# A change to a kernel

A Trainium2 kernel in raw Bass. Each change is traced through the code before it is run; then its result is given, and at the end why.

## The inputs

From the reference program:

~~~python
kernel_name = 'mk_decoder_preln_d1_seqx_r2_e878f8'
~~~

The reference program's inputs, by name, type and shape:

~~~text
x: float32 [16, 224, 512]
ctx_768: float32 [16, 750, 384]
mask_BxS2_bf1: bool [16, 750]
L0_attn_W_in: float32 [3072, 512]
L0_attn_b_in: float32 [3072]
L0_attn_W_out: float32 [512, 1024]
L0_attn_b_out: float32 [512]
L0_xattn_Wq: float32 [512, 512]
L0_xattn_Wk: float32 [384, 512]
L0_xattn_Wv: float32 [384, 512]
L0_xattn_Wo: float32 [512, 512]
L0_ffn_router_w: float32 [8, 512]
L0_ffn_wg: float32 [8, 512, 2048]
L0_ffn_wu: float32 [8, 512, 2048]
L0_ffn_wd: float32 [8, 2048, 512]
~~~

## The kernel

This version passes the check below. Parts that the changes do not touch are left out, as marked.

~~~python
import concourse.bass as bass
from concourse import mybir
from contextlib import ExitStack
import numpy as np
F32 = mybir.dt.float32
F32R = mybir.dt.float32r
I32 = mybir.dt.int32
U32 = mybir.dt.uint32
ALU = mybir.AluOpType
ACT = mybir.ActivationFunctionType
AX = mybir.AxisListType
B, T, D = 16, 224, 512
N = B * T
P = 128
HT = T // 2
KD = D // P
EPS = 1e-5
SH, SD = 16, 64
SG = SH // 4
SV = SH * SD
# ... lines 21 to 32 left out
class Opening:
    def __init__(self, c, nc):
# ... lines 35 to 46 left out
        self.q_st = place("q_st", W, [P, XH, T], F32R)
# ... lines 48 to 63 left out
        self.ident = c.enter_context(nc.sbuf_tensor("ident", [P, P], F32))
        def sem(name):
            return c.enter_context(nc.semaphore(name))
# ... lines 67 to 71 left out
def self_attention(nc, x, ctx, cmask, w_in, b_in, w_out, b_out, w_q, w_k, w_v, router_w, cst, x1, x1n, obias, op):
    with ExitStack() as outer:
        def sb(stack, name, shape, dt=F32):
            return stack.enter_context(nc.sbuf_tensor(name, shape, dt))
        def sem(name):
            return outer.enter_context(nc.semaphore(name))
        ident, win_hi, win_lo = op.ident, op.win_hi, op.win_lo
        wout_hi = sb(outer, "wout_hi", [P, SV // P, D], F32R)
        wout_lo = sb(outer, "wout_lo", [P, SV // P, D], F32R)
        bias = sb(outer, "bias", [P, 24])
# ... lines 82 to 233 left out
        with ExitStack() as c:
# ... lines 235 to 242 left out
            mx = [sb(c, f"mx{i}", [HT, 2, 2]) for i in range(2)]
# ... lines 244 to 246 left out
            pj = c.enter_context(nc.psum_tensor("pj", [P, 512], F32))
            pv = [c.enter_context(nc.psum_tensor(f"pv{i}", [P, 512], F32)) for i in range(2)]
            psS = [c.enter_context(nc.psum_tensor(f"psS{i}", [P, 512], F32)) for i in range(2)]
            psT = [c.enter_context(nc.psum_tensor(f"psT{i}", [P, 512], F32)) for i in range(2)]
            psY = c.enter_context(nc.psum_tensor("psY", [P, 512], F32))
            xres_loaded, xres_ready, stored = sem("xres_loaded"), sem("xres_ready"), op.stored
            qk_full, qk_out, turned, rope, qk_ready = (sem(n) for n in ("qk_full", "qk_out", "turned", "rope", "qk_ready"))
            s_full, s_taken, p_ready, recip, pn_ready = (sem(n) for n in ("s_full", "s_taken", "p_ready", "recip", "pn_ready"))
            t_full, pt_ready, y_full, y_high, y_ready = (sem(n) for n in ("t_full", "pt_ready", "y_full", "y_high", "y_ready"))
            v_full, v_out, o_full, o_ready = (sem(n) for n in ("v_full", "v_out", "o_full", "o_ready"))
            normed, n_stored = sem("normed"), op.n_stored
            swapped = [sem(f"swapped{i}") for i in range(4)]
# ... lines 259 to 270 left out
            with nc.Block() as block:
                @block.sync
                def _(sp):
# ... lines 274 to 297 left out
                    def open_cross():
# ... lines 299 to 301 left out
                        sp.dma_start(op.mk8[:], cmask[0:1, :].to_broadcast((P, S2))).then_inc(op.m_loaded, 16)
                        sp.dma_start(op.rw[:], router_w).then_inc(op.rw_loaded, 16)
                        sp.dma_start(op.ctxt[:], ctx.rearrange("b (k p) d -> b p k d", p=KR)[0]).then_inc(op.c_loaded, 16)
# ... lines 305 to 330 left out
                def _(pe):
# ... lines 332 to 343 left out
                    def project_v(part, h, o):
                        rows, cols = slice(h * HT, (h + 1) * HT), slice(2 * SV + part * 512, 2 * SV + part * 512 + 512)
# ... lines 346 to 349 left out
                    def project_out(part, h, o):
                        rows = slice(h * HT, (h + 1) * HT)
# ... lines 352 to 356 left out
                    def scores(t, par):
                        pe.wait_ge(qk_ready, t + 1)
                        if not below(t, 1):
                            pe.wait_ge(s_taken, 2 * t)
                        hi, lo = qk_hi[par], qk_lo[par]
                        for h in range(2):
                            n, q, to = HT * (h + 1), slice(h * HT, h * HT + HT), h * HT
                            for a, b_ in ((hi, hi), (hi, lo), (lo, hi)):
                                for hd in range(2):
                                    rows = slice(hd * SD, hd * SD + SD)
# ... lines 367 to 459 left out
                def _(act):
                    def out_x(b, h, o):
                        act.wait_ge(x_turned, 2 * b + h + 1)
                        act.activation(xT_hi[:, :, h * HT:(h + 1) * HT],
                                       o[:, 0:KD * HT].rearrange("p (k c) -> p k c", k=KD), ACT.Copy).then_inc(x_high, 1)
                    def out_qk(t, u):
# ... lines 466 to 468 left out
                        for s in range(2):
                            act.activation(qk[u % 4][:, s, :], pj[:, s * T:(s + 1) * T], ACT.Identity,
                                           bias=bias[:, s * 8 + u:s * 8 + u + 1]).then_inc(qk_out, 1)
                    def out_v(n, part, h):
                        act.wait_ge(v_full, n + 1)
                        act.activation(v[:, h, part * 512:part * 512 + 512], pv[h][0:HT, :], ACT.Copy).then_inc(v_out, 1)
                    def exps(t, par):
                        for hd in range(2):
                            act.wait_ge(s_taken, 2 * t + hd + 1)
                            act.activation(pr[par][:, hd, 0:HT], pr[par][:, hd, 0:HT], ACT.Exp, bias=mx[par][:, hd, 0:1], scale=-1.0,
                                           accum_out=sums[par][:, hd, 0:1])
                            act.activation(pr[par][:, hd, HT:3 * HT], pr[par][:, hd, HT:3 * HT], ACT.Exp, bias=mx[par][:, hd, 1:2],
                                           scale=-1.0, accum_out=sums[par][:, hd, 1:2]).then_inc(p_ready, 1)
                    def out_p(t, par):
                        if not below(t, 2):
                            act.wait_ge(y_full, t - 1)
                        for hd in range(2):
                            act.wait_ge(t_full, 2 * t + hd + 1)
                            act.activation(pt[par][:, hd, :], psT[hd][0:HT, 0:3 * HT], ACT.Copy).then_inc(pt_ready, 1)
                    def high_y(t, u):
                        act.wait_ge(y_full, t + 1)
                        act.activation(yT_hi[:, u, :], psY[:, 0:T], ACT.Copy).then_inc(y_high, 1)
# ... lines 491 to 494 left out
                    def batch(b, first, last):
                        t = PAIRS * b
                        for u in range(PAIRS):
# ... lines 498 to 510 left out
                            if u == 4 and not last:
                                out_x(b + 1, 0, pv[0])
                                out_x(b + 1, 1, pj)
                            if u >= 6 and last:
                                high_w(u - 6)
                    def high_w(i):
                        act.wait_ge(op.w_loaded[i], 16)
                        act.activation((op.wq, op.wk, op.wv)[i][0][:], op.raws[i][:], ACT.Copy).then_inc(op.w_hi, 1)
# ... lines 519 to 524 left out
                def _(pool):
                    pool.wait_ge(const_loaded, 48)
                    def turn_at(t, u, n):
                        i = u % 4
                        pool.wait_ge(swapped[i], 64 * n + 64)
                        pool.tensor_tensor(qks[i][:], qks[i][:], cos[:].unsqueeze(1).to_broadcast((P, 2, T)), ALU.mult)
                        pool.tensor_tensor(qk[i][:], qk[i][:], ssin[:].unsqueeze(1).to_broadcast((P, 2, T)), ALU.mult).then_inc(turned, 1)
                    def add_bias(b):
                        pool.wait_ge(xres_loaded, 16 * b + 16)
                        pool.tensor_tensor(xres[:], xres[:], obias[:].unsqueeze(1).to_broadcast((HT, 2, D)), ALU.add).then_inc(xres_ready, 1)
# ... lines 535 to 546 left out
                    pool.memset(op.q_st[96:99, :, :].bitcast(F32), 1.0).then_inc(xres_ready, 1)
                    pool.wait_ge(xres_ready, B + 1)
                @block.vector
                def _(dve):
# ... lines 551 to 562 left out
                    def rotate(t, u):
                        i, par = u % 4, u % 2
                        dve.wait_ge(turned, t + 1)
                        dve.tensor_tensor(qk[i][:], qk[i][:], qks[i][:], ALU.add).then_inc(rope, 1)
# ... lines 567 to 572 left out
                    def mask_max(t, par):
# ... lines 574 to 577 left out
                        for hd in range(2):
                            for h in range(2):
                                n, to = HT * (h + 1), h * HT
                                m = dve.tensor_tensor_reduce(pr[par][:, hd, to:to + n], psS[hd][0:HT, to:to + n], mask[:, h, 0:n],
                                                             -SD ** -0.5, -NEG, ALU.add, ALU.min, mx[par][:, hd, h:h + 1])
                            m.then_inc(s_taken, 1)
# ... lines 584 to 594 left out
                    def residual(b, h):
                        dve.wait_ge(xres_ready, b + 1)
                        dve.wait_ge(o_full, 2 * b + h + 1)
                        dve.tensor_tensor(xres[:, h, :], pv[h][0:HT, :], xres[:, h, :], ALU.add).then_inc(o_ready, 1)
                    rotate(0, 0)
                    def batch(b, first, last):
                        t = PAIRS * b
                        for u in range(PAIRS):
# ... lines 603 to 617 left out
                            if u == 4 and not last:
                                low_x(b + 1, 0, pv[0])
                                low_x(b + 1, 1, pj)
# ... lines 621 to 649 left out
S2, C = 750, 384
KB = 6
KR = S2 // KB
CD = C // P
XH, XD = 16, 32
HALF = S2 // 2
KHALF = (slice(0, 374), slice(374, 750))
# ... lines 657 to 667 left out
BANKS = 3
class Bank:
    def __init__(self, at, b, per_batch):
        self.bank = at % BANKS
        self.n = at + b * per_batch
        self.before = at // BANKS + b * (per_batch // BANKS)
        self.after = self.before + 1
# ... lines 675 to 687 left out
def split_no(b, name):
    def among(names):
        return [n for n in names if n[0] in "XCQK"]
    if isinstance(b, int) and b == -1:
        return among(U_PRE).index(name)
    start = len(among(U_PRE))
    if isinstance(b, int) and b == B - 1:
# ... lines 695 to 700 stand in the diff
    with ExitStack() as outer:
        def sb(stack, name, shape, dt=F32):
            return stack.enter_context(nc.sbuf_tensor(name, shape, dt))
        def sem(name):
            return outer.enter_context(nc.semaphore(name))
        wq, wk, wv, wo, ident, rw = op.wq, op.wk, op.wv, op.wo, op.ident, op.rw
        rwT = sb(outer, "rwT", [P, KD, E])
        with ExitStack() as c:
            xt, xres, ctxt, q_st, mk8 = op.xt, op.xres, op.ctxt, op.q_st, op.mk8
            xT = [sb(c, f"x_xT{i}", [P, KD, T], F32R) for i in range(2)]
            cT = [sb(c, f"cT{i}", [P, CD, S2], F32R) for i in range(2)]
            qT = [sb(c, f"qT{i}", [P, KD, T], F32R) for i in range(2)]
            kT = [[sb(c, f"kT{p}{i}", [P, S2], F32R) for i in range(2)] for p in range(2)]
            k_st = [sb(c, f"k_st{i}", [P, S2], F32R) for i in range(8)]
            v = sb(c, "x_v", [KR, KB, D])
# ... lines 716 to 723 stand in the diff
            xr = sb(c, "x_xr", [HT, 2, D])
            xrT = [sb(c, "x_xrT0", [P, KD, HT]), op.xrT1]
            stats, mv, lnw = sb(c, "x_stats", [HT, 2, 6]), sb(c, "x_mv", [HT, 2, 2]), sb(c, "x_lnw", [HT, 8])
            pj = [c.enter_context(nc.psum_tensor(f"x_pj{i}", [P, 512], F32)) for i in range(BANKS)]
            psS = c.enter_context(nc.psum_tensor("x_psS", [P, 2, 512], F32))
            psE = [c.enter_context(nc.psum_tensor(f"x_psE{i}", [P, 512], F32)) for i in range(2)]
            psYZ = c.enter_context(nc.psum_tensor("x_psYZ", [P, 512], F32))
            psY, psZ = psYZ[:, 0:T], psYZ[:, T:2 * T]
            gate, filled, zeroed, stored, rw_turned, rw_out, wo_loaded = (
                sem("x_" + n) for n in ("gate", "filled", "zeroed", "stored", "rw_turned", "rw_out", "wo_loaded"))
# ... lines 734 to 739 stand in the diff
            newton = sem("x_newton")
            last_sum, last_out, last_added = (sem("x_" + n) for n in ("last_sum", "last_out", "last_added"))
            last_norm = sem("x_last_norm")
            pj_free = [sem(f"x_pj_free{i}") for i in range(BANKS)]
            k_placed = [sem(f"k_placed{j}") for j in range(4)]
            q_placed = [sem(f"q_placed{j}") for j in range(2)]
# ... lines 746 to 749 left out
            cv = ctx.rearrange("b (k p) d -> b p k d", p=KR)
# ... lines 751 to 764 left out
            with nc.Block() as block:
                @block.sync
                def _(sp):
                    def load_x(b, turned=None):
                        if turned is not None:
                            hold(sp, gate, pj_full, turned.n + 1)
                        sp.dma_start(xt[:], at(nv, b, "o p h d -> (o p) h d")).then_inc(x_loaded, 16)
                    def load_ctx(b):
# ... lines 773 to 775 left out
                        sp.dma_start(mk8[:], cmask[b:b + 1, :].to_broadcast((P, S2)) if isinstance(b, int)
                                     else cmask[bass.ds(b, 1), :].to_broadcast((P, S2))).then_inc(m_loaded, 16)
# ... lines 778 to 782 left out
                    def store(b, u):
                        hold(sp, gate, pj_free[u.bank], u.after)
# ... lines 785 to 788 left out
                    def place_k(t, b, g, units):
                        for u in units:
                            hold(sp, gate, pj_free[u.bank], u.after)
                        if g == 0:
                            hold(sp, gate, mask_step, 3 * b + 3)
                        if below(t, 1):
                            sp.wait_ge(zeroed, 1)
                        for j in range(4):
# ... lines 797 to 800 left out
                            slot, src = k_st[4 * (g % 2) + j], kT[g % 2]
                            rows = slice(32 * j, 32 * j + 32)
                            sp.dma_start(slot[0:32, :].bitcast(F32), src[0][rows, :].bitcast(F32)).then_inc(k_placed[j], 16)
                            sp.dma_start(slot[32:64, :].bitcast(F32), src[1][rows, :].bitcast(F32)).then_inc(k_placed[j], 16)
                            sp.dma_start(slot[64:96, :].bitcast(F32), src[0][rows, :].bitcast(F32)).then_inc(k_placed[j], 16)
                            if g < 2:
                                sp.dma_start(slot[96:97, :].bitcast(F32), mk[96:97, :]).then_inc(k_placed[j], 16)
                    def place_q(b, half, units):
                        for u in units:
                            hold(sp, gate, pj_free[u.bank], u.after)
                        if not below(b, 1):
                            hold(sp, gate, st_full, 48 * b - 24 + 24 * half)
                        for j in range(4):
                            rows = slice(32 * j, 32 * j + 32)
                            for s, p in enumerate((0, 0, 1)):
                                sp.dma_start(q_st[32 * s:32 * s + 32, 8 * half + j:8 * half + 8:4, :].bitcast(F32),
                                             qT[p][rows, 2 * half:2 * half + 2, :].bitcast(F32)).then_inc(q_placed[half], 16)
# ... lines 818 to 851 left out
                    sp.dma_start(ov[B - 1], xres[:]).then_inc(stored, 16)
                    sp.wait_ge(xr_ready, 2 * B - 1)
                    sp.wait_ge(last_norm, 1)
                    sp.dma_start(rv[B - 1], xr[:]).then_inc(xr_stored, 16)
                    hold(sp, gate, stored, 16 * B)
# ... lines 857 to 867 stand in the diff
                            n, out = 4 * t + j, ptsum[4 * (g % 2) + j]
                            pool.wait_ge(exp_done, 3 * n + 3)
                            pool.tensor_tensor(part[:], pt[j][:, 0, :], pt[j][:, 1, :], ALU.add).then_inc(parted, 1)
                            pool.wait_ge(parted, 2 * n + 1)
                            pool.tensor_tensor(part[:], part[:], pt[j][:, 2, :], ALU.add).then_inc(parted, 1)
# ... lines 873 to 875 left out
                            pool.tensor_tensor(out[:], part[:, 0:T], part[:, T:2 * T], ALU.add).then_inc(pt_summed, 1)
                            pool.wait_ge(pt_summed, n + 1)
                    def root(b, i):
# ... lines 879 to 886 left out
                        pool.tensor_scalar(a, a, -0.5, 1.5, ALU.mult, ALU.add).then_inc(newton, 1)
# ... lines 888 to 904 left out
                def _(pe):
                    def bank(u):
                        if not (isinstance(u.before, int) and u.before == 0):
                            pe.wait_ge(pj_free[u.bank], u.before)
                        return pj[u.bank]
                    def done(u):
                        pe.wait_ge(pj_free[u.bank], u.after)
                    def turn_x(u, b, h):
                        pe.wait_ge(x_loaded, 16 * b + 16)
                        o = bank(u)
                        for k in range(KD):
                            m = pe.transpose(o[:, k * HT:(k + 1) * HT], xt[:, h, k * P:(k + 1) * P], ident[0:HT, 0:HT])
                        m.then_inc(pj_full, 1)
                    def turn_ctx(u, b, k, s):
                        pe.wait_ge(c_loaded, 16 * b + 16)
                        o = bank(u)
                        for i in range(3):
                            m = pe.transpose(o[:, i * KR:(i + 1) * KR], ctxt[:, 3 * s + i, k * P:(k + 1) * P], ident[0:KR, 0:KR])
                        m.then_inc(pj_full, 1)
                    def project_q(u, i, *x_units):
# ... lines 925 to 930 left out
                        m.then_inc(pj_full, 1)
                    def project_k(u, g, s, *c_units):
                        for x in c_units:
                            done(x)
                        o, cols, rows = bank(u), slice(g * P, (g + 1) * P), KHALF[s]
                        for k in range(CD):
                            m = mm3(pe, o[:, 0:rows.stop - rows.start], (wk[0][:, k, cols], wk[1][:, k, cols]),
                                    (cT[0][:, k, rows], cT[1][:, k, rows]), k == 0, k == CD - 1)
                        m.then_inc(pj_full, 1)
                    def project_v(u, half, r):
                        o, rows, cols = bank(u), slice(r * KR, (r + 1) * KR), slice(half * 256, half * 256 + 256)
                        for k in range(CD):
                            m = mm3(pe, o[0:KR, 0:256], (cT[0][:, k, rows], cT[1][:, k, rows]), (wv[0][:, k, cols], wv[1][:, k, cols]),
                                    k == 0, k == CD - 1)
                        m.then_inc(pj_full, 1)
                    def project_out(u, b, h):
# ... lines 947 to 950 left out
                        m.then_inc(pj_full, 1)
                    def turn_rows(u, b, h, wait=True):
# ... lines 953 to 955 left out
                        for k in range(KD):
                            m = pe.transpose(o[:, k * HT:(k + 1) * HT], xr[:, h, k * P:(k + 1) * P], ident[0:HT, 0:HT])
                        m.then_inc(pj_full, 1)
                    def route(u, *n_units):
                        for x in n_units:
                            done(x)
                        o = bank(u)
                        for h in range(2):
                            for k in range(KD):
# ... lines 965 to 976 stand in the diff
                            pe.wait_ge(s_taken, n)
                        for s in range(2):
                            m = pe.matmul(psS[0:HT, s, 0:376], q_st[0:97, head, h * HT:(h + 1) * HT],
                                          k_st[4 * (g % 2) + j][0:97, SHALF[s]], start=True, stop=True)
                        m.then_inc(s_full, 1)
                    def shifted(t, g, j, units):
                        for i in units:
                            n = 12 * t + 3 * j + i
                            if not below(n, 2):
                                pe.wait_ge(exp_done, n - 1)
# ... lines 987 to 994 stand in the diff
                        if not below(t, 1):
                            pe.wait_ge(y_ready, t)
                        for r in range(KB):
                            for j in range(4):
                                head = 4 * g + j
                                m = pe.matmul(psY[32 * j:32 * j + 32, 0:T], v[:, r, head * XD:(head + 1) * XD],
                                              pt[j][:, r // 2, (r % 2) * T:(r % 2 + 1) * T], start=(r == 0), stop=(r == KB - 1))
                        m.then_inc(y_full, 1)
                    def totals(t, g):
# ... lines 1004 to 1008 left out
                        for j in range(4):
                            m = pe.matmul(psZ[32 * j:32 * j + 32, 0:T], ones[:], ptsum[4 * (g % 2) + j][:], start=True, stop=True)
                        m.then_inc(z_full, 1)
                    pe.wait_ge(op.rw_loaded, 16)
                    for k in range(KD):
                        m = pe.transpose(psYZ[:, k * E:(k + 1) * E], rw[:, k * P:(k + 1) * P], ident[0:E, 0:E])
# ... lines 1015 to 1027 left out
                    pe.wait_ge(zeroed, 1)
# ... lines 1029 to 1130 left out
                    def last_project(h, k):
                        m = pe.matmul(psS[0:HT, h, :], yT[:, k, h * HT:(h + 1) * HT], wo[:, k, :], start=(k == 0), stop=(k == KD - 1))
# ... lines 1133 to 1161 left out
                def _(act):
                    def full(u):
                        act.wait_ge(pj_full, u.n + 1)
                        return pj[u.bank]
                    def high_x(u, h):
                        o = full(u)
                        act.activation(xT[0][:, :, h * HT:(h + 1) * HT], o[:, 0:4 * HT].rearrange("p (k t) -> p k t", k=KD),
                                       ACT.Copy).then_inc(hi_done, 1)
                    def high_ctx(u, k, s):
                        o = full(u)
                        act.activation(cT[0][:, k, s * HALF:(s + 1) * HALF], o[:, 0:HALF], ACT.Copy).then_inc(hi_done, 1)
                    def high_q(u, b, i):
# ... lines 1174 to 1177 left out
                        o = full(u)
                        act.activation(qT[0][:, i, :], o[:, 0:T], ACT.Copy, scale=valid[:, 0:1]).then_inc(hi_done, 1)
                    def high_k(u, b, g, s):
                        if s == 0 and not below(4 * b + g, 2):
                            for j in range(4):
                                act.wait_ge(k_placed[j], placed(b, g - 2) if g > 1 else placed(b - 1, g + 2))
                        o, cols = full(u), KHALF[s]
                        act.activation(kT[g % 2][0][:, cols], o[:, 0:cols.stop - cols.start], ACT.Copy).then_inc(hi_done, 1)
# ... lines 1186 to 1196 stand in the diff
                                for j in range(4):
                                    act.wait_ge(k_placed[j], placed(b - 1, 1))
                            act.wait_ge(m_loaded, 16 * b + 16)
                            act.activation(mk[:], mk8[:], ACT.Copy).then_inc(mask_step, 1)
                        elif i == 1:
                            act.wait_ge(valid_done, b + 1)
                            act.wait_ge(mask_step, 3 * b + 1)
                            act.activation(mk[96:97, :], mk[96:97, :], ACT.Copy, scale=BIG, bias=-BIG).then_inc(mask_step, 1)
                        else:
                            act.wait_ge(mask_step, 3 * b + 2)
                            act.activation(mk[96:97, :], mk[96:97, :], ACT.Copy, scale=valid[96:97, :]).then_inc(mask_step, 1)
                    def normalise(b, halves=range(2)):
# ... lines 1209 to 1214 left out
                        for h in halves:
                            act.activation(xr[:, h, :], xres[:, h, :], ACT.Identity, bias=lnw[:, 6 + h:7 + h],
                                           scale=lnw[:, 2 + h:3 + h]).then_inc(xr_ready, 1)
                    def out_rows(u, h):
                        o = full(u)
                        act.activation(xrT[h][:], o[:, 0:4 * HT].rearrange("p (k t) -> p k t", k=KD), ACT.Copy).then_inc(pj_free[u.bank], 1)
                    def out_logits(u, b):
                        o = full(u)
                        dst = logits[:, 2 * b:2 * b + 2, :] if isinstance(b, int) else logits[:, bass.ds(2 * b, 2), :]
                        act.activation(dst, o[0:HT, 0:2 * E].rearrange("p (h e) -> p h e", h=2), ACT.Copy).then_inc(pj_free[u.bank], 1)
                    def exps(t, j, units):
# ... lines 1226 to 1228 left out
                        for i in units:
                            act.wait_ge(st_full, 3 * n + i + 1)
                            act.activation(pt[j][:, i, :], psE[(j + i) % 2][0:KR, 0:2 * T], ACT.Exp,
                                           scale=XD ** -0.5).then_inc(exp_done, 1)
# ... lines 1233 to 1235 left out
                    act.activation(rwT[:], psYZ[:, 0:KD * E].rearrange("p (k e) -> p k e", k=KD), ACT.Copy).then_inc(rw_out, 1)
# ... lines 1237 to 1249 left out
                    def body(b, first, last):
# ... lines 1251 to 1324 left out
                                elif g == 2 and not last:
                                    high_q(U("Q1"), b + 1, 1)
                                    high_ctx(U("C11"), 1, 1)
                        for g in range(4):
                            n, prev = t + g, not (first and g == 0)
# ... lines 1330 to 1341 stand in the diff
                        exps(n - 1, j, range(3))
                    for h in range(2):
                        out_rows(unit_of(B - 1, f"N{h}_14"), h)
                    out_logits(unit_of(B - 1, "L_14"), B - 2)
                    normalise(B - 1, [0])
# ... lines 1347 to 1349 left out
                def _(dve):
                    def any_key(b):
                        dve.wait_ge(mask_step, 3 * b + 1)
                        dve.tensor_reduce(valid[:], mk[:], AX.X, ALU.max).then_inc(valid_done, 1)
                    def hi_ready(b, name):
                        dve.wait_ge(hi_done, split_no(b, name) + 1)
                    def low_x(b, h):
# ... lines 1357 to 1359 left out
                        dve.tensor_tensor(xT[1][:, :, cols], pj[u.bank][:, 0:4 * HT].rearrange("p (k t) -> p k t", k=KD),
                                          xT[0][:, :, cols].bitcast(F32), ALU.subtract).then_inc(pj_free[u.bank], 1)
                    def low_ctx(b, k, s):
# ... lines 1363 to 1365 left out
                        dve.tensor_tensor(cT[1][:, k, cols], pj[u.bank][:, 0:HALF], cT[0][:, k, cols].bitcast(F32),
                                          ALU.subtract).then_inc(pj_free[u.bank], 1)
                    def low_q(b, i):
                        u = unit_of(b, f"Q{i}")
                        hi_ready(b, f"Q{i}")
                        dve.scalar_tensor_tensor(qT[1][:, i, :], pj[u.bank][:, 0:T], valid[:, 0:1], qT[0][:, i, :].bitcast(F32),
                                                 ALU.mult, ALU.subtract).then_inc(pj_free[u.bank], 1)
                    def low_k(b, g, s):
                        u, cols = unit_of(b, f"K{g}{s}"), KHALF[s]
                        hi_ready(b, f"K{g}{s}")
                        dve.tensor_tensor(kT[g % 2][1][:, cols], pj[u.bank][:, 0:cols.stop - cols.start],
# ... lines 1377 to 1388 stand in the diff
                        dve.reciprocal(rz[:, cols], psZ[:, cols]).then_inc(recip, 1)
                    def out_y(t, g, out=None):
                        dve.wait_ge(recip, 2 * t + 2)
                        if out is not None:
                            dve.wait_ge(pj_full, out.n + 1)
                        dve.tensor_tensor(yT[:, g, :], psY, rz[:], ALU.mult).then_inc(y_ready, 1)
                    def residual(u, b, h):
                        dve.wait_ge(xres_loaded, 16 * b + 16)
                        dve.wait_ge(pj_full, u.n + 1)
                        dve.tensor_tensor(xres[:, h, :], pj[u.bank][0:HT, :], xres[:, h, :], ALU.add).then_inc(pj_free[u.bank], 1)
                    def router_norm(b, part, units=None):
                        k = RLN_STEPS * b + (10 if isinstance(b, int) and b == B - 1 else 0)
                        a, y, w, shift = (lnw[:, 2 * i:2 * i + 2] for i in range(4))
                        if part == 0:
                            for h in range(2):
                                if units is None:
                                    dve.wait_ge(last_added, h + 1)
                                else:
                                    hold(dve, gate, pj_free[units[h].bank], units[h].after)
                                dve.bn_stats(stats[:, h, :], xres[:, h, :]).then_inc(rln, 1)
                        elif part == 1:
                            hold(dve, gate, rln, k + 2)
                            for h in range(2):
                                dve.bn_aggr(mv[:, h, :], stats[:, h:h + 1, :]).then_inc(rln, 1)
                            dve.wait_ge(rln, k + 4)
                            dve.tensor_scalar(w, mv[:, :, 1], EPS, None, ALU.add).then_inc(rln, 1)
                        elif part == 2:
                            dve.wait_ge(rln, k + 5)
# ... lines 1417 to 1422 stand in the diff
                    for s in range(2):
                        for k in range(CD):
                            low_ctx(-1, k, s)
                    for i in range(2):
                        low_q(-1, i)
# ... lines 1428 to 1500 left out
                    def root(n):
                        a, y, w, shift = (lnw[:, 2 * i:2 * i + 2] for i in range(4))
                        for i in range(3):
# ... lines 1504 to 1508 left out
                            dve.scalar_tensor_tensor(y, a, 1.5, y, ALU.add, ALU.mult).then_inc(rln, 1)
# ... lines 1510 to 1512 left out
                    def normalise(b, halves, count):
                        dve.wait_ge(xr_stored, 16 * b)
                        for h in halves:
                            dve.tensor_scalar(xr[:, h, :], xres[:, h, :], lnw[:, 2 + h:3 + h], lnw[:, 6 + h:7 + h], ALU.mult,
                                              ALU.add).then_inc(count, 1)
# ... lines 1518 to 1525 left out
                    dve.tensor_reduce(ptsum[7][:], pt[3][:].rearrange("p a (s t) -> p t (a s)", s=2), AX.X, ALU.add).then_inc(last_sum, 1)
# ... lines 1527 to 1530 left out
                    for h in range(2):
                        dve.wait_ge(last_out, h + 1)
                        dve.tensor_tensor(xres[:, h, :], psS[0:HT, h, :], xres[:, h, :], ALU.add).then_inc(last_added, 1)
# ... lines 1534 to 1539 left out
                    dve.wait_ge(pj_full, u.n + 1)
                    dve.tensor_copy(xrT[1][:], pj[u.bank][:, 0:4 * HT].rearrange("p (k t) -> p k t", k=KD)).then_inc(pj_free[u.bank], 1)
# ... lines 1542 to 1544 left out
SLOT_TILES = -(-CAP // P)
# ... lines 1546 to 1549 left out
NT = N // HT
# ... lines 1551 to 1577 left out
def experts(nc, out, w_g, w_u, w_d, cst, rows_w, logits):
    with ExitStack() as c:
        def sb(name, shape, dt=F32):
            return c.enter_context(nc.sbuf_tensor(name, shape, dt))
        def sem(name):
            return c.enter_context(nc.semaphore(name))
        def psum(name):
            return c.enter_context(nc.psum_tensor(name, [P, 512], F32))
        consts = sb("r_consts", [P, C_END - 1024])
        ident = sb("r_ident", [P, P])
# ... lines 1588 to 1591 left out
        prob, rest, pick, weight = (sb("g_" + n, [HT, NT, E]) for n in ("prob", "rest", "pick", "weight"))
# ... lines 1593 to 1601 left out
        value = sb("value", [HT, 2, P, 2, SLOT_TILES], BF16)
# ... lines 1603 to 1620 left out
        load = {m: [sem(f"load_{m}{i}") for i in range(2)] for m in "gud"}
        names = ("gate", "gu_hi", "gu_lo", "d_hi", "d_lo", "up", "silu", "mul", "h_hi", "h_lo", "d_used", "y_full", "y_out",
                 "x_up", "x_hi", "x_lo", "wcol", "gidx", "xg", "cur", "scat", "sidx")
        S = {n: sem("e_" + n) for n in names}
        first_rows = [sem(f"first_rows{t}") for t in range(SLOT_TILES)]
        names = ("c_loaded", "step", "shifted", "exped", "sorted", "w_ready", "w_stored", "w_turned", "counted", "summed", "totals",
                 "carried", "placed", "pos_turned", "one_ready", "one_used", "tabled", "same_ready")
        c_loaded, step, shifted, exped, sorted_, w_ready, w_stored, w_turned, counted, summed, totals, carried, placed, pos_turned, \
            one_ready, one_used, tabled, same_ready = (sem("g_" + n) for n in names)
# ... lines 1630 to 1645 left out
        with nc.Block() as block:
            @block.sync
            def _(sp):
                def sl(view, e, dims):
                    return view[e] if isinstance(e, int) else view[bass.ds(e, 1)].rearrange(dims)
                def fetch_up(e, f, i, first):
                    n = FT * e + f
                    cols = slice(f * P, f * P + P) if isinstance(f, int) else bass.ds(f * P, P)
                    for k, (m, src, dst) in enumerate((("g", w_g, raw_g), ("u", w_u, raw_u))):
# ... lines 1655 to 1680 left out
                sp.dma_start(ident[:], cst[:, 0:P]).then_inc(c_loaded, 16)
# ... lines 1682 to 1699 left out
            def _(pool):
# ... lines 1701 to 1716 left out
                def expert(e, last):
                    pool.wait_ge(tabled, 2 * e + 2 if below(e, 2) else 6)
                    pool.tensor_copy(sidx[:], rows_of(scatter_rows, e)).then_inc(S["sidx"], 1)
                    for t in range(SLOT_TILES):
                        rows, k, cols, end = rows_now(t)
# ... lines 1722 to 1738 left out
                    for t in range(SLOT_TILES):
                        hold(pool, S["gate"], S["y_out"], SLOT_TILES * e + t + 1)
                        rows, _, cols, end = rows_now(t)
# ... lines 1742 to 1750 left out
            def _(pe):
# ... lines 1752 to 1840 left out
                def expert(e, j, last):
# ... lines 1842 to 1848 left out
                    def step(m, i, f):
# ... lines 1850 to 1868 left out
            def _(act):
                def high(m, i, value, raw, hi, count):
                    act.wait_ge(load[m][i % 2], value)
                    act.activation(hi[i % 2][:], raw[i][:], ACT.Copy).then_inc(S[count], 1)
                def step(n, e, f, next_=True, turned=None):
# ... lines 1874 to 1927 left out
            def _(dve):
# ... lines 1929 to 2021 left out
                def tables(lo, hi, rows):
# ... lines 2023 to 2027 left out
                    full, rest = slice(0, SLOT_TILES - 1), SLOT_TILES - 1
# ... lines 2029 to 2143 left out
~~~

## The check

Each version is built for the chip and then run in the instruction-level simulator with its race detector on. The run must end, and the outputs must be finite and agree with the reference within bounds. A version can fail by a data race, a semaphore race, a deadlock, NaN or inf, wrong values, a read of memory that it has not written, or a refusal by the build. The simulator fills memory that was never written with NaN and refuses most reads of bytes that still belong to an earlier tile.

## Change 1, to the kernel above

~~~diff
--- before.py
+++ after.py
@@ -695,6 +695,8 @@
         return start + len(among(UNITS)) * (B - 1) + among(U_LAST).index(name)
     return start + len(among(UNITS)) * b + among(UNITS).index(name)
 E = 8
+MROWS = 1 + 2 * 2 * 2
+M_END = 96 + MROWS
 RLN_STEPS = 2 + 2 + 3
 NEWTON_STEPS = 3 * 4 + 2
 def cross_attention(nc, x1, x1n, ctx, cmask, w_o, router_w, cst, x2, rows_w, logits, op):
@@ -716,8 +718,8 @@
             ones = sb(c, "x_ones", [KR, XD])
             valid = sb(c, "valid", [P, 1])
             mk = sb(c, "mk", [P, S2])
-            mx = sb(c, "x_mx", [HT, 4, 2])
-            less = sb(c, "x_less", [P, 1])
+            mx = sb(c, "x_mx", [HT, 2, M_END])
+            sel, pick = sb(c, "x_sel", [P, 5]), sb(c, "x_pick", [P, 6])
             pt = [op.pt[0], sb(c, "x_pt1", [KR, 3, 2 * T]), op.pt[2], op.pt[3]]
             part, yT, rz = op.part, op.yT, op.rz
             ptsum = [sb(c, f"ptsum{i}", [KR, T]) for i in range(8)]
@@ -734,6 +736,7 @@
             x_loaded, c_loaded, m_loaded, xres_loaded = op.x_loaded, op.c_loaded, op.m_loaded, op.xres_loaded
             pj_full, hi_done, s_full, s_taken, m_high, valid_done = (
                 sem("x_" + n) for n in ("pj_full", "hi_done", "s_full", "s_taken", "m_high", "valid_done"))
+            m_twice = sem("x_m_twice")
             st_full, exp_done, y_full, z_full, recip, y_ready, mask_step, parted, pt_summed = (
                 sem("x_" + n) for n in ("st_full", "exp_done", "y_full", "z_full", "recip", "y_ready", "mask_step", "parted", "pt_summed"))
             rln, xr_ready, xr_stored = (sem("x_" + n) for n in ("rln", "xr_ready", "xr_stored"))
@@ -857,11 +860,27 @@
                     hold(sp, gate, xr_stored, 16 * B)
                 @block.gpsimd
                 def _(pool):
-                    fills = [(ones[:], 1.0), (less[:], -1.0), (less[96:97, :], 0.0)]
-                    fills += [(k[96:99, :].bitcast(F32), 1.0) for k in k_st]
-                    for n, (f, value) in enumerate(fills):
-                        pool.memset(f, value).then_inc(filled, 1)
-                        pool.wait_ge(filled, n + 1)
+                    def unit_cols(a, step):
+                        return ident[:, 97 + a:97 + a + step + 1:step]
+                    def add(out, a, b, n):
+                        pool.tensor_tensor(out, a, b, ALU.add).then_inc(filled, 1)
+                        pool.wait_ge(filled, n)
+                    add(pick[:, 0:2], unit_cols(0, 4), unit_cols(1, 4), 1)
+                    add(pick[:, 2:4], unit_cols(2, 4), unit_cols(3, 4), 2)
+                    add(pick[:, 4:6], pick[:, 0:2], pick[:, 2:4], 3)
+                    for j, k in enumerate(k_st):
+                        pool.tensor_copy(k[96:M_END, :],
+                                         pick[96:M_END, 4 + j % 2:5 + j % 2].to_broadcast((MROWS, S2))).then_inc(filled, 1)
+                        pool.wait_ge(filled, 4 + j)
+                    add(sel[:, 0:2], unit_cols(2, 1), unit_cols(6, 1), 12)
+                    add(sel[:, 2:4], unit_cols(0, 1), unit_cols(4, 1), 13)
+                    add(sel[:, 2:4], sel[:, 2:4], sel[:, 0:2], 14)
+                    pool.tensor_scalar(sel[:, 2:4], sel[:, 2:4], -1.0, None, ALU.mult).then_inc(filled, 1)
+                    pool.wait_ge(filled, 15)
+                    pool.memset(mx[:], 0.0).then_inc(filled, 1)
+                    pool.wait_ge(filled, 16)
+                    pool.memset(ones[:], 1.0).then_inc(filled, 1)
+                    pool.wait_ge(filled, 17)
                     pool.nop().then_inc(zeroed, 1)
                     def sum_blocks(t, g, heads=range(4)):
                         for j in heads:
@@ -965,12 +984,9 @@
                                 m = pe.matmul(o[0:HT, h * E:(h + 1) * E], xrT[h][:, k, :], rwT[:, k, :], start=(k == 0), stop=(k == KD - 1))
                         m.then_inc(pj_full, 1)
                     def turn_max(u, t, i):
-                        pe.wait_ge(s_taken, 8 * t + 4 * i + 4)
+                        pe.wait_ge(m_twice, 2 * t + i + 1)
                         o = bank(u)
-                        for n in range(4):
-                            m = pe.transpose(o[:, n * HT:(n + 1) * HT], mx[:, 2 * i + n // 2, n % 2:n % 2 + 1].to_broadcast((HT, P)),
-                                             ident[0:HT, 0:HT])
-                        m.then_inc(pj_full, 1)
+                        pe.transpose(o[0:M_END, 0:HT], mx[:, i, :], ident[0:HT, 0:HT]).then_inc(pj_full, 1)
                     def scores(t, g, j, h):
                         n, head = 8 * t + 2 * j + h, 4 * g + j
                         if not below(n, 1):
@@ -987,8 +1003,8 @@
                             for s in range(2):
                                 r = 2 * i + s
                                 m = pe.matmul(psE[(j + i) % 2][0:KR, s * T:(s + 1) * T],
-                                              k_st[4 * (g % 2) + j][0:99, r * KR:(r + 1) * KR],
-                                              q_st[0:99, 4 * g + j, :], start=True, stop=True)
+                                              k_st[4 * (g % 2) + j][0:M_END, r * KR:(r + 1) * KR],
+                                              q_st[0:M_END, 4 * g + j, :], start=True, stop=True)
                             m.then_inc(st_full, 1)
                     def values(t, g):
                         pe.wait_ge(exp_done, 12 * t + 12)
@@ -1186,11 +1202,16 @@
                     def out_v(u, half, r):
                         o = full(u)
                         act.activation(v[:, r, half * 256:half * 256 + 256], o[0:KR, 0:256], ACT.Copy).then_inc(pj_free[u.bank], 1)
+                    def max_twice(t, i):
+                        act.wait_ge(s_taken, 8 * t + 4 * i + 4)
+                        rows = mx[:, i, 97:M_END].rearrange("p (j a h) -> p j a h", j=2, a=2)
+                        act.activation(rows[:, :, 1, :], rows[:, :, 0, :], ACT.Copy).then_inc(m_twice, 1)
                     def high_max(u, g, i):
-                        o = full(u)
-                        act.activation(q_st[96:99, 4 * g + 2 * i:4 * g + 2 * i + 2, :],
-                                       o[96:99, 0:2 * T].rearrange("p (j t) -> p j t", j=2), ACT.Identity,
-                                       bias=ident[96:99, 96:97], scale=ident[96:99, 98:99]).then_inc(m_high, 1)
+                        o, head = full(u), 4 * g + 2 * i
+                        for h in range(2):
+                            act.activation(q_st[96:M_END, head:head + 2, h * HT:(h + 1) * HT],
+                                           o[96:M_END, 0:HT].unsqueeze(1).to_broadcast((MROWS, 2, HT)), ACT.Identity,
+                                           bias=ident[96:M_END, 96:97], scale=sel[96:M_END, h:h + 1]).then_inc(m_high, 1)
                     def mask(b, i):
                         if i == 0:
                             if not below(b, 1):
@@ -1330,12 +1351,17 @@
                             for j in range(4):
                                 if prev:
                                     exps(n - 1, j, range(3) if j == 3 else (0, 1))
+                                    if j == 0:
+                                        max_twice(n - 1, 1)
                                 first_gap(g, j)
                                 if prev and j < 3:
                                     exps(n - 1, j, (2,))
                                 second_gap(g, j)
+                                if j == 2:
+                                    max_twice(n, 0)
                     all_batches(act, body)
                     n = 4 * B
+                    max_twice(n - 1, 1)
                     exps(n - 1, 0, range(3))
                     high_max(unit_of(B - 1, "M1_4"), 3, 1)
                     for j in range(1, 4):
@@ -1377,12 +1403,16 @@
                                           kT[g % 2][0][:, cols].bitcast(F32), ALU.subtract).then_inc(pj_free[u.bank], 1)
                     def maximum(t, j, h):
                         dve.wait_ge(s_full, 8 * t + 2 * j + h + 1)
-                        dve.tensor_reduce(mx[:, j, h:h + 1], psS[0:HT, :, 0:376], AX.XY, ALU.max).then_inc(s_taken, 1)
+                        at_col = 97 + 4 * (j % 2) + h
+                        dve.tensor_reduce(mx[:, j // 2, at_col:at_col + 1], psS[0:HT, :, 0:376], AX.XY, ALU.max).then_inc(s_taken, 1)
                     def low_max(u, n, g, i):
-                        dve.wait_ge(m_high, n)
-                        rows = q_st[96:99, 4 * g + 2 * i:4 * g + 2 * i + 2, :]
-                        dve.scalar_tensor_tensor(rows, pj[u.bank][96:99, 0:2 * T].rearrange("p (j t) -> p j t", j=2),
-                                                 less[96:99, 0:1], rows.bitcast(F32), ALU.mult, ALU.add).then_inc(pj_free[u.bank], 1)
+                        head = 4 * g + 2 * i
+                        dve.wait_ge(m_high, 2 * n)
+                        for h in range(2):
+                            rows = q_st[96:M_END, head:head + 2, h * HT:(h + 1) * HT]
+                            m = dve.scalar_tensor_tensor(rows, pj[u.bank][96:M_END, 0:HT].unsqueeze(1).to_broadcast((MROWS, 2, HT)),
+                                                         sel[96:M_END, 2 + h:3 + h], rows.bitcast(F32), ALU.mult, ALU.add)
+                        m.then_inc(pj_free[u.bank], 1)
                     def invert(t, i):
                         dve.wait_ge(z_full, t + 1)
                         cols = slice(i * HT, i * HT + HT)
@@ -1417,6 +1447,7 @@
                             dve.tensor_scalar(y.bitcast(I32), w.bitcast(I32), 1, None, ALU.arith_shift_right).then_inc(rln, 1)
                             dve.wait_ge(rln, k + 6)
                             dve.tensor_scalar(y.bitcast(I32), y.bitcast(I32), -1.0, float(0x5F3759DF), ALU.mult, ALU.add).then_inc(rln, 1)
+                    dve.wait_ge(zeroed, 1)
                     any_key(0)
                     for h in range(2):
                         low_x(-1, h)
~~~

### Trace

1. The hunks, in order.
- Constants: `MROWS` = 9, `M_END` = 105.
- `mx` becomes [112, 2, 105]; `less` goes; `sel` [128, 5] and `pick` [128, 6] arrive.
- New semaphore `m_twice`.
- GpSimd prologue: builds `pick`, rows 96:105 of the eight `k_st`, `sel`, zeroes `mx`, fills `ones`; `filled` counts to 17, then `zeroed`.
- `turn_max`: one transpose into `o[0:105, 0:112]`, waits on `m_twice`.
- `shifted`: contracts over 105 rows of `k_st` and `q_st`.
- ScalarE: new `max_twice`; `high_max` writes `q_st[96:105]` in two instructions, two increments of `m_high`.
- ScalarE loop and tail: three call sites of `max_twice`.
- VectorE: `maximum` writes column `97 + 4*(j%2) + h`; `low_max` has two instructions and waits for `2 * n`.
- VectorE prologue: waits on `zeroed`.

2. Prologue values. `unit_cols(0, 4)` is `ident[:, 97:102:4]`, columns 97 and 101. So `pick[:,0:2]` = (e97+e98, e101+e102), and `unit_cols(2,4)`, `unit_cols(3,4)` give (e99+e100, e103+e104). `pick[:,4]` is one on rows 97..100, `pick[:,5]` on rows 101..104. Slot number parity equals head parity, since the slot is `4 * (g % 2) + j`. `sel[:,0]` = e99+e103, `sel[:,1]` = e100+e104, `sel[:,2]` = −(e97+e101+e99+e103), `sel[:,3]` = −(e98+e102+e100+e104). Column 4 of `sel` is never read. The counts run 1, 2, 3, then 4..11, then 12..17, and each matches its wait, so every GpSimd read follows a completed write.

3. The arithmetic. After the transpose, PSUM row 97+4j'+2a+h holds the maximum M of head j', half h, provided `max_twice` has copied a=0 to a=1. For h=0, `high_max` writes 1 on row 96 (bias `ident[96,96]`), hi(M) on rows 99 and 103, zero elsewhere. `low_max` adds PSUM × `sel[:,2]`: row 97 becomes −M, row 99 becomes hi−M. With float32r rounding row 97 is −hi, so the two rows sum to −M. Rows 98 and 100 stay zero for h=0. For an even head `k_st` is one on 97..100 only, which picks j'=0. Row 96 is 0×0+1, because column 96 of `mx` stays at the memset's zero. The shift is right.

4. Are rows 99..104 of `q_st` written before they are read? The earlier memset covers only `q_st[96:99]`. `scores` reads `[0:97]`. `shifted` reads `[0:105]` of head 4g+j, for which `high_max` wrote both halves of rows 96:105. The waits of `shifted` on `low_max` are in left-out lines. `q_st` is [P, XH, T], so the rows exist. `k_st[96:105]` is written by the copy, and `place_k` overwrites row 96 after `sp.wait_ge(zeroed, 1)`. Columns 0..96 of `mx` come from the memset; TensorE has `pe.wait_ge(zeroed, 1)`. No unwritten read appears.

5. Operand legality. Partition ranges 96..104 start at a quadrant boundary. `low_max` has one PSUM tensor input, and `sel` and `rows` both start at partition 96. The transpose output is 105 partitions × 112 fp32, inside one bank. GpSimd touches no PSUM. `pool.tensor_copy(k[96:M_END, :], ...)` writes a float32r tile without the earlier bitcast; the Trainium skill does not say whether GpSimd may write that dtype, so this stays a small open build risk.

6. `m_twice` counts. Group n=0: j=2 gives `max_twice(0,0)`, value 1, and `turn_max(t=0,i=0)` waits for 1. Group 1: j=0 gives `max_twice(0,1)`, value 2; j=2 gives `max_twice(1,0)`, value 3 = 2·1+0+1. Last: n = 64 calls `max_twice(63,1)`, value 128 = 2·63+2. The counts agree. `m_high` now rises by 2 per call and `low_max` waits for `2 * n`, which covers both activations.

7. Can ScalarE's new wait deadlock? `max_twice(n,0)` waits for `s_taken` ≥ 8n+4, that is scores of heads 0 and 1 of group n, at the end of trip j=2. `max_twice(n-1,1)` waits for 8n after `exps(n-1, 0, (0,1))`. The tail has `high_max(M1_4)` after `exps(n-1,0,..)`, so unit M1 sits in the gap after j=0, behind `max_twice(n-1,1)`. TensorE's order of `scores`, `turn_max` and `shifted` is left out, so the cycle cannot be formed from the printed lines.

8. Who orders ScalarE's first read of `sel`? `high_max` follows `full(u)`, which follows the transpose, which follows `pe.wait_ge(zeroed, 1)` if that precedes the loop. `zeroed` rides on a `nop`, but `pool.wait_ge(filled, 17)` stands before it, so the writes are complete. VectorE has its own new wait, which also orders the `mx` memset before `maximum`. This closes.

9. Reuse of `mx`, reader ScalarE. `max_twice(t,i)` reads a=0 columns; `maximum(t+1, 2i, h)` overwrites them. Chain: `m_twice` → `turn_max(t,i)` → later `scores(t+1, 2i, h)` on TensorE → `s_full` → `maximum`. It holds if `turn_max(t,i)` precedes `scores(t+1,2i,·)`. The transpose in the earlier version read the same heads' maxima, `mx[:, 2*i + n//2]`, and needed that order or the `low_max` route; either route also passes through `m_twice` now. For i=1, M1 runs at j=0 of the next group and head 2 is scored later. For i=0, M0 runs after j=2 of the same group.

10. Reuse of `mx`, writer ScalarE. `max_twice(t+1,i)` writes a=1 columns that `turn_max(t,i)` read. ScalarE has by then waited in `full(u)` of `high_max(t,i)` for that transpose's `pj_full`, and `s_taken` ≥ 8(t+1)+4i+4 follows later TensorE work too. The transpose reads all of `mx[:, i, :]`, while concurrent `maximum` calls write `mx[:, 1-i, :]`, different bytes. Source and destination of the copy are disjoint columns (97,98,101,102 against 99,100,103,104).

11. Same-engine neighbours. The two `high_max` activations write disjoint column halves and only read the bank. The two `low_max` instructions are disjoint as well; only the second increments `pj_free`, and the Trainium skill, page "PSUM — Partial Sum Buffer", gives the VectorE queue as strict FIFO, with increments firing on completion. VectorE reads the bank after both ScalarE reads through `m_high`, so no bank collision arises. `high_max` now overwrites nine rows that `shifted` of the previous batch read; the writers and readers are the same instructions as for rows 96:99, and ScalarE has waited on `st_full` in `exps` for those heads long before. Row 96 is read by `scores` of the same heads, finished through `s_taken` before the transpose.

12. Space. `mx` grows from 32 to 840 bytes per partition, `sel` and `pick` add 44, `less` frees 4. The total cannot be formed. One semaphore is added.

13. Weighing. Values, counts and first writes close on the printed lines. The open points are the float32r write on GpSimd and the unseen TensorE order. The riskiest new access is `max_twice` writing `mx` between `maximum` and the transpose; `act.wait_ge(s_taken, 8 * t + 4 * i + 4)` and `pe.wait_ge(m_twice, 2 * t + i + 1)` close it. The version is expected to pass.

Verdict before the run: it passes the check (chance of passing: 66 in 100).

### Result

The version passed the check.

## Why change 1 passed

A near version failed with a data race:

~~~text
PsumBankConflict: PSUM bank conflict (core 0): DVE READ(x_pj1) and the earlier Activation READ(x_pj1) both use PSUM bank 1, partitions 96-127, and nothing orders them: the earlier instruction is Activation instruction #1313 and engine DVE is only synchronized with Activation instructions through #1312.
Prior Instruction I-9338 : ACT Activation out=[dt.float32r@q_st_59_set+344176:[[3584, 9], [224, 2], [1, 112]]] in=[dt.float32@x_pj1_set+49152:[[512, 9], [0, 2], [1, 112]], dt.float32@ident_set+12384:[[128, 9], [1, 1]], dt.float32@x_sel_set+481:[[5, 9], [1, 1]], 0] func=ActivationFunctionType.Identity  update:S[x_m_high]++1
[cut]
~~~

From that version to this one:

~~~diff
--- before.py
+++ after.py
@@ -1408,6 +1408,6 @@
                     def low_max(u, n, g, i):
                         head = 4 * g + 2 * i
+                        dve.wait_ge(m_high, 2 * n)
                         for h in range(2):
-                            dve.wait_ge(m_high, 2 * n - 1 + h)
                             rows = q_st[96:M_END, head:head + 2, h * HT:(h + 1) * HT]
                             m = dve.scalar_tensor_tensor(rows, pj[u.bank][96:M_END, 0:HT].unsqueeze(1).to_broadcast((MROWS, 2, HT)),
~~~

The delicate place is the PSUM bank that `high_max` (ScalarE) and `low_max` (VectorE) both read at `[96:M_END, 0:HT]`. The change splits `high_max` into two activations, each adding 1 to `m_high`. The deciding rule is in the Trainium skill, page "PSUM — Partial Sum Buffer": two engines on one bank × quadrant at once collide, reads against reads included. The message applies the same rule.

`dve.wait_ge(m_high, 2 * n)` stands before the `h` loop, so VectorE reads the bank only after both activations complete.

The near version waited `2 * n - 1 + h` inside the loop. That orders each half of `q_st` correctly, but `h` = 0 starts after only the first activation. The prior instruction in the message is the second activation: `q_st` offset 344176 = 96·3584 + 112 and `x_sel` offset 481 = 96·5 + 1, so `h` = 1. VectorE was synchronized only through #1312, one short of #1313. The VectorE instruction is not printed; it is likely the `h` = 0 `scalar_tensor_tensor`.

Before the change there was one activation, so `dve.wait_ge(m_high, n)` covered it. Behaviour on a chip is not run.

The trace in hindsight. Step 11 decided it: "VectorE reads the bank after both ScalarE reads through `m_high`", with the count from step 6. Step 13 ranked `max_twice` as the riskiest access, while the near failure lies at the `low_max` wait.

Several steps rested on left-out lines:
- Step 4: the waits of `shifted`.
- Step 6: the callers' value of `n`.
- Steps 7, 9 and 10: TensorE's order and where M0 and M1 sit.
- Step 8: where `pe.wait_ge(zeroed, 1)` stands.
- Step 11: the reuse of the `q_st` rows.

The pass settles, for the build and the simulator only, the GpSimd float32r write, the deadlock question, the reuse of `mx` and the space.

To carry over. When one ScalarE read of a PSUM bank is split into several instructions, check that VectorE's first access to the same bank and quadrant waits for the last of them. A wait per half orders the SBUF data but not the bank.
